# A change to a kernel

A Trainium2 kernel in raw Bass. Each change is traced through the code before it is run; then its result is given, and at the end why.

## The inputs

From the reference program:

~~~python
kernel_name = 'mk_perceiver_d1_seqx_r8_58e566'
~~~

The reference program's inputs, by name, type and shape:

~~~text
x: float32 [32, 64, 256]
ctx_2048: float32 [32, 1601, 256]
L0_xattn_wq: float32 [256, 256]
L0_xattn_bq: float32 [256]
L0_xattn_wkv: float32 [512, 256]
L0_xattn_bkv: float32 [512]
L0_xattn_wp: float32 [256, 256]
L0_xattn_bp: float32 [256]
L0_attn_x_proj_w: float32 [160, 256]
L0_attn_dt_proj_w: float32 [256, 128]
L0_attn_dt_proj_b: float32 [256]
L0_attn_A_log: float32 [256, 16]
L0_attn_D_param: float32 [256]
L0_ffn_gate_w: float32 [64, 256]
L0_ffn_w_gate: float32 [64, 96, 256]
L0_ffn_w_up: float32 [64, 96, 256]
L0_ffn_w_down: float32 [64, 256, 96]
~~~

## The kernel

This version passes the check below. Parts that the changes do not touch are left out, as marked.

~~~python
from contextlib import ExitStack
import numpy as np
import concourse.bass as bass
from concourse import mybir
F32 = mybir.dt.float32
F32R = mybir.dt.float32r
BF16 = mybir.dt.bfloat16
U32 = mybir.dt.uint32
ALU = mybir.AluOpType
ACT = mybir.ActivationFunctionType
AX = mybir.AxisListType
P = 128
B, N, D = 32, 64, 256
# ... lines 14 to 16 left out
TOK = B * N
PAIRS = TOK // P
HG = 8
STRIPS = 4
KT = (M + P - 1) // P
NS, R = 16, 128
E, TOPK, FF = 64, 8, 96
CAP = 2 * TOK * TOPK // E
CT = CAP // P
MAGIC = 12582912.0
EPS = 1e-5
STEPS = 4
SLOTS = STEPS * STRIPS
# ... lines 30 to 33 left out
ALL_STRIPS = PAIRS * SLOTS
CLEARS = 2 * SLOTS
Y_CLEARS = 16
XW = D + 2 * TOPK
# ... lines 38 to 43 left out
LAG = 4
LEAD = 6
OF = 4
# ... lines 47 to 66 stand in the diff
def in_flight(G):
    return [(G - 1 - k, k) for k in range(STRIPS) if 0 <= G - 1 - k < ALL_STRIPS]
def values_at(G):
    i, slot = divmod(G, SLOTS)
    if 2 <= slot <= 8 and i < PAIRS:
        return i, 1, slot - 2
    if slot >= 10 and i + 1 < PAIRS:
        return i + 1, 0, slot - 10
    if slot == 0 and 0 < i < PAIRS:
        return i, 0, len(V_UNITS) - 1
    return None
def small_at(G, place):
    i, slot = divmod(G, SLOTS)
    p = mixer_at(G)[0]
# ... lines 81 to 87 stand in the diff
            if 0 <= n < PAIRS * STEPS:
                jobs.append(("O", n))
# ... lines 90 to 95 stand in the diff
def jobs_at(G):
    turns = [("T", G, k) for k in range(STRIPS)] if 0 < G <= ALL_STRIPS else []
    v = [("V",) + values_at(G)] if values_at(G) else []
    keys = [("K", G + LEAD)] if G + LEAD < ALL_STRIPS else []
    if G % SLOTS in NO_VALUES:
# ... lines 101 to 104 left out
START = [("K", 0), ("K", 1), ("XQ", 0), ("K", 2), ("Q", 0), ("K", 3), ("K", 4), ("K", 5)]
JOBS = (START + [("V", 0, 0, unit) for unit in range(len(V_UNITS))]
        + [job for G in range(END) for job in jobs_at(G)])
# ... lines 108 to 119 left out
def part_at(G, at):
    i, slot = divmod(G, SLOTS)
    if slot not in at:
        return None
    ahead, c = at[slot]
    return (2 * i + ahead, c) if 2 * i + ahead < BATCHES else None
# ... lines 126 to 141 stand in the diff
    if isinstance(value, int) and value <= 0:
        return
    eng.wait_ge(sem, value)
class Chain:
    def __init__(self, eng, sem, turn, per, pause=None):
        self.eng, self.sem, self.base, self.per, self.n, self.pause = eng, sem, turn * per, per, 0, pause
    def __call__(self, ins):
        self.n += 1
        ins.then_inc(self.sem, 1)
        self.eng.wait_ge(self.sem, self.base + self.n)
    def carried(self, ins=None):
        if ins is not None:
            self(ins)
        self.n += 1
        self.eng.memset(self.pause, 0.0).then_inc(self.sem, 1)
    def end(self):
        assert self.n == self.per, self.n
def mixer_phase(nc, io, dram):
    with ExitStack() as ctx:
        def sb(name, shape, dt=F32):
            return ctx.enter_context(nc.sbuf_tensor("sb_" + name, shape, dt))
        def sem(name):
            return ctx.enter_context(nc.semaphore(name))
# ... lines 165 to 173 left out
        cols = sb("cols", [P, 2, DT])
# ... lines 175 to 181 left out
        before = sb("before", [P, P], BF16)
        ones = sb("ones", [P, P], BF16)
        iota_e = sb("iota_e", [P, E])
        pause, pause_q, pause_p = (sb(n, [P, 1]) for n in ("pause", "pause_q", "pause_p"))
        neg_half = sb("neg_half", [P, 1])
# ... lines 187 to 191 left out
        Q = [sb(f"Q{n}", [P, STRIPS, 2, 2, N]) for n in range(2)]
# ... lines 193 to 201 left out
        st = sb("st", [P, 64])
# ... lines 203 to 207 left out
        ln2T = sb("ln2T", [P, DT, P])
# ... lines 209 to 220 left out
        bx = sb("bx", [P, NS, P])
        wq_rows, wp_rows = (bx[:, n:n + 4, :].rearrange("p (k a) b -> p k (a b)", k=DT) for n in (4, 8))
        y = z
        x3 = x2
        row3 = sb("row3", [P, XW])
        ln3 = row3[:, 0:D]
        tokid = sb("tokid", [P, TOPK])
        none = sb("none", [P, 4 * XW])
        ln3T = oqT
        pr = sb("pr", [P, E])
        pr2 = sb("pr2", [P, E])
        sel = sb("sel", [P, E], BF16)
# ... lines 233 to 240 left out
        S = ctx.enter_context(nc.psum_tensor("S", [P, 2048], F32))
# ... lines 242 to 259 left out
        ring_full = sem("ring_full")
# ... lines 261 to 267 left out
        s_done = sem("s_done")
        max_done = sem("max_done")
        exp_done = sem("exp_done")
# ... lines 271 to 276 stand in the diff
        bc_out = sem("bc_out")
        b_in = sem("b_in")
        c_in = sem("c_in")
        x3_out = sem("x3_out")
        scattered = sem("scattered")
        idx_seen = sem("idx_seen")
        xe_clear = sem("xe_clear")
        none_up = sem("none_up")
# ... lines 285 to 291 stand in the diff
            (wkv_in[:], io["wkvT"].rearrange("(k p) o -> p k o", p=P)),
            (q_cols[:], io["bq"]), (k_cols[:], io["bk"]),
        )
        loads = (
# ... lines 296 to 299 left out
            (cols[:, 0, :], io["dtb"]), (cols[:, 1, :], io["Dp"]),
# ... lines 301 to 304 left out
        DTB, DP = range(2)
        scores_of = S[:].rearrange("p (c k) -> p c k", c=QUADS)[:, :, 0:CK]
        def step_of(n):
            j, s = divmod(n % SLOTS, STRIPS)
            return divmod(j, DT) + (s,)
        @block.sync
        def _(sp):
# ... lines 312 to 351 left out
            for G in range(END):
                i, slot = divmod(G, SLOTS)
# ... lines 354 to 357 left out
                if slot == 0 and cur:
                    deal_queries(i, 1)
                if slot == 12 and nxt:
# ... lines 361 to 363 left out
                elif G < CLEARS + Y_CLEARS:
                    clear_y(G - CLEARS)
                if slot == 0 and nxt:
                    sp.wait_ge(ring_full, full_at("XQ", i))
                    sp.dma_start(x_q[:], x_rows(i + 1)).then_inc(x_in, 16)
                if slot == 3 and 1 <= i <= PAIRS:
                    after(sp, dve_up, dve_at(i - 2, "X2"))
# ... lines 371 to 373 left out
                if m == 2 and p is not None:
                    sp.wait_ge(ring_free["dve"], free_at("xp", p))
                    sp.dma_start(dram["bc"], BCT[:]).then_inc(bc_out, 16)
                    sp.wait_ge(bc_out, 16 * (p + 1))
                    for part, landed in enumerate((b_in, c_in)):
# ... lines 379 to 386 stand in the diff
        @block.gpsimd
        def _(pool):
            pool.memset(ident[:], 0.0).then_inc(consts, 1)
# ... lines 390 to 392 left out
            pool.memset(neg_half[:], -0.5).then_inc(consts, 1)
            pool.iota(iota_e[:], [[1, E]], base=0, channel_multiplier=0,
                      allow_small_or_imprecise_dtypes=True).then_inc(consts, 1)
            pool.iota(base_e[:], [[CAP, E]], base=0, channel_multiplier=0,
# ... lines 397 to 410 left out
            def rstd_q(i):
                pool.wait_ge(var_up, i + 1)
                pool.tensor_tensor(st[:, 1:2], st[:, 0:1], neg_half[:], ALU.pow).then_inc(rstd_up, 1)
            def part_q(i):
# ... lines 415 to 419 left out
                pool.tensor_tensor(q_own[:], *of_heads, ALU.mult).then_inc(q_up, 1)
            def scan_input(p, unit):
                h, q = divmod(unit, NS // QS)
                if unit == 0:
                    pool.wait_ge(dve_up, dve_at(p, "U"))
                    pool.wait_ge(b_in, (p + 1) * 16)
                if h == 1:
                    pool.wait_ge(dve_y, p * UNITS + q + 1)
                mine = slice(q * QS, (q + 1) * QS)
                pool.tensor_tensor(bx[:, mine, :], u[:, h, :].unsqueeze(1).to_broadcast([P, QS, P]), BC[:, mine, :],
                                   ALU.mult).then_inc(pool_up, 1)
            def scatter(p, part):
                if p == 0 and part == 0:
                    pool.wait_ge(xe_clear, 16 * CLEARS)
                if part == 0:
                    pool.wait_ge(routed, p + 1)
                    pool.tensor_tensor(pause_p[:], neg_half[:], neg_half[:], ALU.add).then_inc(idx_seen, 1)
                    pool.wait_ge(idx_seen, p + 1)
                for t in range(part * TOPK // 4, (part + 1) * TOPK // 4):
                    pool.indirect_dma_start(
                        dram["xe"], bass.IndirectOffsetOnAxis(ap=sc_idx[:, t:t + 1], axis=0),
                        row3[:], None, bounds_check=E * CAP - 1, oob_is_err=False).then_inc(scattered, 16)
            rstd_q(0)
# ... lines 443 to 453 stand in the diff
                if prev and i < PAIRS:
                    for unit in range(UNITS // 2):
# ... lines 456 to 458 left out
                for part in range(4):
                    if ended and i != PAIRS:
                        scatter(i - 2, part)
                    if prev and i < PAIRS:
                        scan_input(i - 1, UNITS // 2 + part)
                if i == PAIRS:
                    for part in range(4):
                        scatter(i - 2, part)
            pool.wait_ge(scattered, 16 * TOPK * PAIRS)
        @block.tensor
        def _(pe):
            def take(*job):
                had = held_by(*job)
                if had is not None:
# ... lines 473 to 488 left out
            def q_mm(pair):
                W = take("Q", pair)
                pe.wait_ge(ring_free["dve"], free_at("XQ", pair))
# ... lines 492 to 517 left out
            def scores(n):
                half, g, s = step_of(n)
                if s == 0 and g == 0:
                    pe.wait_ge(q_in[half], 16 * QUADS * (n // SLOTS + 1))
# ... lines 522 to 538 left out
            def times_v(G):
                strips = in_flight(G)
                if G <= ALL_STRIPS:
                    pe.wait_ge(ring_free["act"], free_at("T", G, 0))
                    if (G - 1) % (2 * STRIPS) == 0:
                        pe.wait_ge(ring_free["dve"], free_at("V", (G - 1) // SLOTS, step_of(G - 1)[0], len(V_UNITS) - 1))
# ... lines 545 to 560 left out
            def turn_two(p, name, src, ready, value):
                W = take(name, p)
                pe.wait_ge(ready, value)
                for k in range(DT):
                    ins = pe.transpose(W[:, k * P:(k + 1) * P], src(k), ident[:])
                ins.then_inc(ring_full, 1)
            def rest(name, p):
# ... lines 568 to 575 left out
                if name == "ln2T":
                    turn_two(p, "ln2T", lambda k: ln2[:, k * P:(k + 1) * P], dve_up, dve_at(p, "LN2"))
                if name == "xp":
                    W = take("xp", p)
                    pe.wait_ge(ring_free["dve"], free_at("ln2T", p))
                    for k in range(DT):
                        pe.matmul(W[:, 0:P], xpT[:, k, 0:R], ln2T[:, k, :], start=(k == 0), stop=(k == DT - 1))
                    for k in range(DT):
                        ins = pe.matmul(W[0:2 * NS, P:2 * P], xpT[:, k, R:R + 2 * NS], ln2T[:, k, :],
# ... lines 585 to 589 left out
                    for h in range(DT):
                        ins = pe.matmul(W[:, h * P:(h + 1) * P], dpT[:, h * P:(h + 1) * P], dlT[:], start=True, stop=True)
                    ins.then_inc(ring_full, 1)
# ... lines 593 to 599 stand in the diff
                    for k in range(DT):
                        ins = pe.matmul(W[:, 0:E], ln3T[:, k, :], gateT[:, k, :], start=(k == 0), stop=(k == DT - 1))
# ... lines 602 to 608 stand in the diff
                h, q = divmod(unit, NS // QS)
                if unit == 0:
                    take("yT", LAST)
                W = ring[bank_of("yT", LAST)]
                pe.wait_ge(dve_y, LAST * UNITS + unit + 1)
                if q == 0:
                    pe.matmul(W[:, h * P:(h + 1) * P], y[:, h, :], ident[:], start=True, stop=False)
                for n in range(q * QS, (q + 1) * QS):
                    ins = pe.matmul(W[:, h * P:(h + 1) * P], bx[:, n, :], ident[:], start=False, stop=(n == NS - 1))
                if unit == UNITS - 1:
                    ins.then_inc(ring_full, 1)
                else:
                    ins.then_inc(y_mm, 1)
            turn_w(wq_rows, S, 1)
            pe.wait_ge(kv_in, 16 * len(kv_loads))
            for name, n in START:
                if name == "K":
                    k_mm(n)
                elif name == "XQ":
# ... lines 628 to 646 left out
            for G in range(END):
# ... lines 648 to 652 left out
                if G % SLOTS in NO_VALUES:
# ... lines 654 to 669 left out
                    small(G, 1)
                    if in_flight(G) and G <= ALL_STRIPS:
                        times_v(G)
# ... lines 673 to 681 stand in the diff
            def part_ctx(batch, c):
                act.wait_ge(ctx_in[c], 16 * (batch + 1))
                if batch > 0:
# ... lines 685 to 703 left out
            def soft(n):
# ... lines 705 to 707 left out
                slot = n % SLOTS
                act.activation(probs[n % 2][:].rearrange("p (c k) -> p c k", c=QUADS), scores_of, ACT.Exp, bias=negmax[:, slot:slot + 1],
                               accum_out=den[:, slot:slot + 1]).then_inc(exp_done, 1)
# ... lines 711 to 713 left out
                if s == 0 and n >= 2 * STRIPS:
                    act.wait_ge(ring_full, full_at("O", n // STRIPS - 2))
                act.activation(OT[n // STRIPS % 2][32 * s:32 * s + 32, :], O[32 * s:32 * s + 32, 0:P], ACT.Copy).then_inc(ot_up, 1)
# ... lines 717 to 723 stand in the diff
                    ins.then_inc(act_up, 1)
            act.wait_ge(kv_in, 16 * len(kv_loads))
            act.activation(wkv_hi[:], wkv_in[:], ACT.Copy).then_inc(wkv_hi_up, 1)
# ... lines 727 to 735 left out
            for G in range(END):
                p, m = mixer_at(G)
# ... lines 738 to 744 left out
                    turned(G, 0)
                    turned(G, 1)
                if part_at(G, PART_AT):
# ... lines 748 to 756 stand in the diff
                    act.wait_ge(dve_up, dve_at(p, "Z"))
                    act.activation(ez, negz, ACT.Exp).then_inc(act_up, 1)
                if strip and G % SLOTS not in NO_VALUES:
                    turned(G, 2)
                if m == 3 and p is not None:
                    act.wait_ge(dve_up, dve_at(p, "EZ"))
                    act.activation(lz, ez1, ACT.Ln).then_inc(act_up, 1)
                if strip:
# ... lines 765 to 774 stand in the diff
        @block.vector
        def _(dve):
            def scale_of(link, rows, s0):
                link(dve.tensor_reduce(st[:, s0:s0 + 1], rows, AX.X, ALU.max, apply_absolute_value=True))
                link(dve.tensor_scalar(st[:, s0:s0 + 1], st[:, s0:s0 + 1], 1.0 / 127.0, 1e-8, ALU.mult, ALU.max))
                link(dve.reciprocal(st[:, s0 + 1:s0 + 2], st[:, s0:s0 + 1]))
# ... lines 781 to 783 left out
            def rounded(link, out, rows, s0):
                link(dve.tensor_scalar(out, rows, st[:, s0 + 1:s0 + 2], MAGIC, ALU.mult, ALU.add))
                link(dve.tensor_scalar(out, out, MAGIC, 127.0, ALU.subtract, ALU.min))
                return dve.tensor_scalar(out, out, -127.0, st[:, s0:s0 + 1], ALU.max, ALU.mult)
            def moments(link, x, s0, bn0):
                link.carried(dve.bn_stats(st[:, bn0:bn0 + 6], x))
                link(dve.bn_aggr(st[:, bn0 + 6:bn0 + 8], st[:, bn0:bn0 + 6]))
                return dve.tensor_scalar(st[:, s0:s0 + 1], st[:, bn0 + 7:bn0 + 8], EPS, None, ALU.add)
            def bank(*job):
                return ring[bank_of(*job)]
            dve.memset(S[:, 512 * (QUADS - 1) + CK_LAST:512 * (QUADS - 1) + CK], LOWEST).then_inc(lowest, 1)
# ... lines 795 to 813 left out
            def moments_q(pair):
                link = Chain(dve, dve_q, pair, Q_LINKS, pause_q[:])
                dve.wait_ge(x_in, 16 * (pair + 1))
                moments(link, x_q[:], 0, 32).then_inc(var_up, 1)
# ... lines 818 to 824 left out
            def x_up(pair):
                dve.wait_ge(ring_full, full_at("XQ", pair))
                dve.tensor_copy(xqT[:].rearrange("p k t -> p (k t)"), bank("XQ", pair)[:, 0:D]).then_inc(ring_free["dve"], 1)
            def q_out(pair):
                dve.wait_ge(ring_full, full_at("Q", pair))
                after(dve, q_up, pair)
                for g in range(DT):
                    ins = dve.tensor_scalar(q_f[:, :, g, :], bank("Q", pair)[:, g * P:(g + 1) * P].rearrange("p (b n) -> p b n", b=2),
                                            q_cols[:, g:g + 1], DH ** -0.5, ALU.add, ALU.mult)
                ins.then_inc(ring_free["dve"], 1)
                dve.wait_ge(ring_free["dve"], free_at("Q", pair))
                dve.memset(pause_q[:], 0.0).then_inc(q_f_up, 1)
            def part_low(batch, c):
                dve.wait_ge(ctx_hi_up, batch * QUADS + c + 1)
                own = slice(c * CK, (c + 1) * CK)
                dve.tensor_tensor(ctx_lo[:, :, own], ctx_t[:, :, own], ctx_hi[:, :, own].bitcast(F32), ALU.subtract).then_inc(ctx_lo_up, 1)
            def v_up(pair, b, unit):
# ... lines 842 to 846 left out
                dve.tensor_copy(V[b][0:keys_in(tiles[-1]), tiles[0]:tiles[-1] + 1, :].rearrange("p t d -> p (t d)"),
                                bank("V", pair, b, unit)[0:keys_in(tiles[-1]), 0:len(tiles) * D]).then_inc(ring_free["dve"], 1)
            def strip_max(n):
                slot = n % SLOTS
                dve.wait_ge(s_done, n + 1)
                dve.tensor_reduce(negmax[:, slot:slot + 1], scores_of, AX.XY, ALU.max, negate=True).then_inc(max_done, 1)
            def norm_o(step):
# ... lines 854 to 858 left out
                dve.reciprocal(rd, den[:, STRIPS * j:STRIPS * (j + 1)]).then_inc(dve_o, 1)
                dve.wait_ge(dve_o, step + 1)
                dve.wait_ge(ring_full, full_at("O", step))
                for h in range(2):
                    rows = slice(h * N, (h + 1) * N)
                    ins = dve.tensor_tensor(
                        o_tok[b * N:(b + 1) * N, g * P:(g + 1) * P].rearrange("n (s h d) -> n s h d", h=2, d=DH)[:, :, h, :],
                        W[rows, 0:P].rearrange("n (s h d) -> n s h d", h=2, d=DH)[:, :, h, :],
                        rd[rows, :].unsqueeze(2).to_broadcast([N, STRIPS, DH]), ALU.mult)
                ins.then_inc(ring_free["dve"], 1)
            def copy_out(name, p, dst):
                dve.wait_ge(ring_full, full_at(name, p))
                dve.tensor_copy(dst, bank(name, p)[:, 0:D]).then_inc(ring_free["dve"], 1)
            def scan_unit(p, unit, link):
                h, q = divmod(unit, NS // QS)
                mine = bx[:, q * QS:(q + 1) * QS, :]
                dve.wait_ge(act_up, act_at(p, "AB" + UNIT_NAMES[unit]))
                link(dve.memset(abar[q].rearrange("p n (b t) -> p n b t", b=2)[:, :, :, 0:1], 0.0))
# ... lines 877 to 886 stand in the diff
                own = slice(q * QS, (q + 1) * QS)
                mine = bx[:, own, :]
                flat = mine.rearrange("p n t -> p (n t)")
                if unit == 0:
                    dve.wait_ge(dve_up, dve_at(LAST, "U"))
                    for k in range(DT):
                        dve.tensor_scalar(y[:, k, :], ln2T[:, k, :], cols[:, DP, k:k + 1], None, ALU.mult)
                    dve.wait_ge(b_in, (LAST + 1) * 16)
                if h == 1:
                    dve.wait_ge(y_mm, q + 1)
                dve.tensor_tensor(mine, u[:, h, :].unsqueeze(1).to_broadcast([P, QS, P]), BC[:, own, :], ALU.mult).then_inc(last_in, 1)
                dve.wait_ge(act_up, act_at(LAST, "AB" + UNIT_NAMES[unit]))
# ... lines 899 to 922 stand in the diff
                if m == 3:
                    W = bank("dt", p)
                    dve.wait_ge(ring_full, full_at("dt", p))
                    link(dve.tensor_scalar(z[:, 0, :], W[:, 0:P], cols[:, DTB, 0:1], None, ALU.add))
                    dve.tensor_scalar(z[:, 1, :], W[:, P:2 * P], cols[:, DTB, 1:2], None, ALU.add).then_inc(ring_free["dve"], 1)
                    dve.wait_ge(ring_free["dve"], free_at("dt", p))
                    up(dve.scalar_tensor_tensor(negz, z[:], -1.0, z[:], ALU.mult, ALU.min))
                if m == 13:
                    after(dve, x3_out, 16 * p)
# ... lines 932 to 938 stand in the diff
                    dve.wait_ge(act_up, act_at(p, "PROBS"))
                    link(dve.reciprocal(st[:, 26:27], st[:, 25:26]))
                    link.carried(dve.tensor_scalar(pr[:], pr[:], st[:, 26:27], None, ALU.mult))
# ... lines 942 to 948 stand in the diff
                    link(dve.tensor_tensor(oq[:], o_tok[:], bv_row[:], ALU.add))
                    up(quantise(link, oq[:], oq[:], 4))
                if m == 1:
                    dve.wait_ge(xr_in, 16 * (p + 1))
                    link(dve.tensor_tensor(x_res[:], x_res[:], bp_row[:], ALU.add))
                    if p == LAST:
                        early_route.append(route_begin(LAST - 1))
                    after(dve, x3_out, 16 * p)
                    dve.wait_ge(ring_full, full_at("proj", p))
                    dve.tensor_tensor(x2[:], bank("proj", p)[:, 0:D], x_res[:], ALU.add).then_inc(ring_free["dve"], 1)
                    dve.wait_ge(ring_free["dve"], free_at("proj", p))
                    up(dve.bn_stats(st[:, 40:46], x2[:]))
                    dve.wait_ge(dve_up, dve_at(p, "X2"))
                    link.carried()
                    link(dve.bn_aggr(st[:, 46:48], st[:, 40:46]))
                    up(dve.tensor_scalar(st[:, 8:9], st[:, 47:48], EPS, None, ALU.add))
                    dve.wait_ge(pool_up, pool_at(p, "R2"))
                    up(dve.tensor_scalar(ln2[:], x2[:], st[:, 46:47], st[:, 9:10], ALU.subtract, ALU.mult))
                if m == 2:
                    after(dve, bc_out, 16 * p)
                    if p == LAST:
                        route_end(LAST - 1, early_route[0])
                    W = bank("xp", p)
                    dve.wait_ge(ring_full, full_at("xp", p))
                    link(dve.tensor_copy(dlT[:], W[:, 0:P]))
                    dve.tensor_copy(BCT[:], W[0:2 * NS, P:2 * P]).then_inc(ring_free["dve"], 1)
                if m == 3:
                    dve.wait_ge(act_up, act_at(p, "EXPZ"))
                    up(dve.tensor_scalar(ez1, ez, 1.0, None, ALU.add))
                    dve.wait_ge(dve_up, dve_at(p, "EZ"))
                    link(dve.scalar_tensor_tensor(negz, ez1, 1.0, ez, ALU.subtract, ALU.subtract))
                    dve.wait_ge(act_up, act_at(p, "LNZ"))
                    link(dve.tensor_tensor(negz, lz, negz, ALU.subtract))
                    link(dve.scalar_tensor_tensor(dt_[:], z[:], 0.0, negz, ALU.max, ALU.add))
                    up(dve.tensor_tensor(u[:], dt_[:], ln2T[:], ALU.mult))
# ... lines 984 to 993 stand in the diff
                    W = bank("pos", p)
                    dve.wait_ge(ring_full, full_at("pos", p))
# ... lines 996 to 1001 stand in the diff
                                                ALU.mult, accum_out=slot_[:, t:t + 1])
            def route_begin(p):
                link = Chain(dve, dve_r, p, ROUTE_LINKS)
# ... lines 1005 to 1009 left out
            def route_end(p, link):
                link(dve.scalar_tensor_tensor(pos, idx, -float(CAP), slot_, ALU.mult, ALU.add))
                link(dve.tensor_scalar(ok, pos, float(CAP), None, ALU.is_lt))
                link(dve.tensor_tensor(scores_all[:, bass.ds(p * TOPK, TOPK)], top[:], ok, ALU.mult))
                link(dve.tensor_scalar(row3[:, D:D + TOPK], idx, 1.0, None, ALU.add))
                link(dve.tensor_scalar(row3[:, D + TOPK:XW], tokid[:], float(p * P * TOPK), None, ALU.add))
                link(dve.tensor_scalar(out_, ok, -float(2 * E * CAP), float(2 * E * CAP), ALU.mult, ALU.add))
                dve.tensor_tensor(out_, out_, slot_, ALU.add).then_inc(dve_r, 1)
                dve.wait_ge(dve_r, p * ROUTE_LINKS + ROUTE_LINKS)
# ... lines 1019 to 1025 left out
            dve.tensor_tensor(wkv_lo[:], wkv_in[:], wkv_hi[:].bitcast(F32), ALU.subtract).then_inc(wkv_lo_up, 1)
# ... lines 1027 to 1034 left out
            for name, n in START:
                if name == "XQ":
                    x_up(0)
                if name == "Q":
# ... lines 1039 to 1047 left out
            for G in range(END):
                i, slot = divmod(G, SLOTS)
                p, m = mixer_at(G)
                mix, nxt = p is not None, i + 1 < PAIRS
                v = values_at(G)
                for job in small_at(G, 0) if slot in FREED_FIRST else []:
                    if job[0] == "O":
                        norm_o(job[1])
                    if job[0] == "oqT":
# ... lines 1057 to 1103 stand in the diff
        def sb(name, shape, dt=F32):
            return ctx.enter_context(nc.sbuf_tensor("sb_" + name, shape, dt))
        def sem(name):
            return ctx.enter_context(nc.semaphore(name))
        X3_AT = E // 2
# ... lines 1109 to 1114 left out
        place = sb("place", [P, CT])
# ... lines 1116 to 1126 left out
        G = ctx.enter_context(nc.psum_tensor("G", [P, CAP], F32))
        U = ctx.enter_context(nc.psum_tensor("U", [P, CAP], F32))
# ... lines 1129 to 1157 left out
        def _(sp):
# ... lines 1159 to 1171 left out
            for e in range(E):
# ... lines 1173 to 1175 left out
                if e == X3_AT:
                    sp.dma_start(dram["x3_sb"][:], dram["x3"].rearrange("(i p) d -> p i d", p=P)).then_inc(dram["x3_in"], 16)
                load_d(e)
        @block.gpsimd
        def _(pool):
# ... lines 1181 to 1192 left out
            for n in range(DEEP):
                pool.wait_ge(y_out[n], rows_out(E))
# ... lines 1195 to 1264 left out
        def _(dve):
            def split(e):
                dve.wait_ge(w_hi_up, e + 1)
                dve.tensor_tensor(w_lo[e % 2][:], wgu[e % 2][:], w_hi[e % 2][:].bitcast(F32), ALU.subtract).then_inc(w_lo_up, 1)
# ... lines 1269 to 1272 left out
            def split_down(e):
# ... lines 1274 to 1276 left out
                dve.tensor_tensor(hid_lo[e % 2][:], hid[:], hid_hi[e % 2][:].bitcast(F32), ALU.subtract).then_inc(down_lo_up, 1)
            def find_places(e):
                dve.wait_ge(x_in[e % 2], in_count(e))
                dve.scalar_tensor_tensor(match[:], xg[e % 2][:, :, D:D + TOPK], float(e + 1), xg[e % 2][:, :, D + TOPK:XW],
                                         ALU.is_equal, ALU.mult).then_inc(match_up, 1)
                dve.wait_ge(match_up, e + 1)
                dve.tensor_reduce(place[:], match[:], AX.X, ALU.add).then_inc(place_sum, 1)
# ... lines 1284 to 1286 left out
                dve.tensor_scalar(places[e % PLACES][:], place[:], float(NO_PLACE), None, ALU.add).then_inc(places_up, 1)
# ... lines 1288 to 1290 left out
            for e in range(E):
# ... lines 1292 to 1294 left out
                dve.tensor_tensor(hid[:], U[0:FF, :], sg[:], ALU.mult).then_inc(hid_up, 1)
# ... lines 1296 to 1300 left out
def combine_phase(nc, io, dram, out):
    with ExitStack() as ctx:
        def sb(name, shape, dt=F32):
            return ctx.enter_context(nc.sbuf_tensor("sb_" + name, shape, dt))
        def sem(name):
            return ctx.enter_context(nc.semaphore(name))
# ... lines 1307 to 1353 left out
        def _(sp):
# ... lines 1355 to 1365 left out
            for n in range(DEEP):
                sp.wait_ge(o_out[n], 16 * (PAIRS // DEEP))
        @block.vector
        def _(dve):
            dve.wait_ge(dram["x3_in"], 16)
            for i in range(PAIRS):
                n, turn = i % DEEP, i // DEEP + 1
                dve.wait_ge(y_in[n], 16 * turn)
                for t in range(HERE):
                    dve.scalar_tensor_tensor(acc[:, i, :], rows[n][:, t, :], score(i, t), acc[:, i, :],
                                             ALU.mult, ALU.add).then_inc(acc_up, 1)
                    dve.wait_ge(acc_up, i * STEPS_HERE + t + 1)
                dve.wait_ge(sum_up, i + 1)
                dve.tensor_tensor(acc[:, i, :], summed[i % 2][:], acc[:, i, :], ALU.add).then_inc(acc_up, 1)
def perceiver(nc, ins, out):
    with ExitStack() as ctx:
        dram = {
            "bc": nc.dram_tensor("bc_scratch", (2 * NS, P), F32).ap(),
            "x3": nc.dram_tensor("x3_scratch", (TOK, D), F32).ap(),
            "xe": nc.dram_tensor("xe_scratch", (E * CAP, XW), F32).ap(),
            "y": nc.dram_tensor("y_scratch", (TOK * TOPK, D), F32).ap(),
            "scores_sb": ctx.enter_context(nc.sbuf_tensor("scores_all", [P, PAIRS * TOPK], F32)),
# ... lines 1388 to 1393 left out
def laid_out(inputs):
    a = {k: np.asarray(v) for k, v in inputs.items()}
    def cols(v):
# ... lines 1397 to 1417 left out
    arrays, ins = {}, {}
# ... lines 1419 to 1421 left out
        ins[name] = nc.dram_tensor(name, a.shape, mybir.dt.from_np(a.dtype), kind="ExternalInput").ap()
# ... lines 1423 to 1426 left out
~~~

## The check

Each version is built for the chip and then run in the instruction-level simulator with its race detector on. The run must end, and the outputs must be finite and agree with the reference within bounds. A version can fail by a data race, a semaphore race, a deadlock, NaN or inf, wrong values, a read of memory that it has not written, or a refusal by the build. The simulator fills memory that was never written with NaN and refuses most reads of bytes that still belong to an earlier tile.

## Change 1, to the kernel above

~~~diff
--- before.py
+++ after.py
@@ -47,20 +47,27 @@
 BATCHES = B
 PART_AT = {1: (1, 0), 2: (1, 1), 3: (1, 2), 4: (1, 3), 7: (2, 0), 8: (2, 1), 10: (2, 2), 11: (2, 3)}
 LOAD_AT = {2: (2, 0), 3: (2, 1), 4: (2, 2), 5: (2, 3), 8: (3, 0), 9: (3, 1), 11: (3, 2), 12: (3, 3)}
-END = SLOTS * (PAIRS + 1) + LAG
+LATE = 2
+END = SLOTS * (PAIRS + 1) + LAG + LATE
 FREED_FIRST = (5, 10)
 LAST = PAIRS - 1
 MIX = {(4, 0): ["O3"], (5, 0): ["oqT"], (5, 1): ["proj"], (6, 0): ["ln2T"], (6, 1): ["xp"], (7, 0): ["dt"],
-       (9, 0): ["XQ"], (9, 2): ["Q"], (10, 0): ["O0"], (14, 0): ["O1"], (1, 0): ["yT"],
-       (2, 0): ["O2", "ln3T"], (2, 1): ["logits"], (3, 2): ["pos"]}
+       (9, 0): ["XQ"], (9, 2): ["Q"], (10, 0): ["O0"], (14, 0): ["O1"], (2, 0): ["O2"], (3, 0): ["yT"],
+       (4, 1): ["ln3T"], (4, 2): ["logits"], (5, 2): ["pos"]}
+LATE_NAMES = ("yT", "ln3T", "logits", "pos")
 QS = NS // 4
 UNITS = 2 * NS // QS
-FIRST_DECAY = 4
-SUMMED_LATE = (0, 1, 2)
+UNIT_AT = (5, 6, 8, 9, 11, 12, 13, 14)
 def mixer_at(G):
     i, slot = divmod(G, SLOTS)
     p, m = (i - 1, slot - LAG) if slot >= LAG else (i - 2, slot - LAG + SLOTS)
     return (p, m) if 0 <= p < PAIRS else (None, m)
+def late_at(G):
+    p, m = mixer_at(G - LATE)
+    return (p, m) if m > 12 else (None, m)
+def unit_at(G, ahead=0):
+    p, m = mixer_at(G)
+    return (p, UNIT_AT.index(m + ahead)) if p is not None and m + ahead in UNIT_AT else (None, None)
 def group(n, k):
     first = sum(WIDTHS[(n + 1 + j) % STRIPS] for j in range(k))
     return range(first, first + WIDTHS[(n + 1 + k) % STRIPS])
@@ -81,7 +88,7 @@
     jobs = []
     names = MIX.get((slot, place), [])
     if i == PAIRS and slot in (3, 4) and place == 0:
-        names = ["O3"] if slot == 3 else []
+        names = ["yT", "O3"] if slot == 3 else []
     for name in names:
         if name in ("O0", "O1", "O2", "O3"):
             n = (i if name in ("O0", "O1") else i - 1) * STEPS + int(name[1])
@@ -90,6 +97,9 @@
         elif name in ("XQ", "Q"):
             if i + 1 < PAIRS:
                 jobs.append((name, i + 1))
+        elif name in LATE_NAMES:
+            if late_at(G)[0] is not None:
+                jobs.append((name, late_at(G)[0]))
         elif p is not None:
             jobs.append((name, p))
     return jobs
@@ -126,16 +136,18 @@
 def multiplied_at(n, t):
     return next(n + 1 + k for k in range(STRIPS) if t in group(n, k))
 UNIT_NAMES = [f"{u // 4}{u % 4}" for u in range(8)]
-DVE_ORDER = (["OQ", "X2", "V2", "LN2", "Z", "EZ", "U"] + ["S" + u for u in UNIT_NAMES] + ["V3", "LN3", "LOGITS", "SEL"])
+DVE_ORDER = ["OQ", "X2", "V2", "LN2", "Z", "EZ", "U"]
+SCAN_ORDER = ["S" + u for u in UNIT_NAMES]
+LATE_ORDER = ["V3", "LN3", "LOGITS", "SEL"]
 ACT_ORDER = ["EXPZ", "LNZ"] + ["AB" + u for u in UNIT_NAMES] + ["PROBS"]
 POOL_ORDER = ["R2"] + ["BX" + u for u in UNIT_NAMES] + ["R3"]
 Q_LINKS = 9
-B_LINKS, ROUTE_LINKS = 58, 9
+B_LINKS, ROUTE_LINKS = 54, 9
 def in_order(order):
     def at(i, name):
         return i * len(order) + order.index(name) + 1
     return at
-dve_at, act_at, pool_at = (in_order(o) for o in (DVE_ORDER, ACT_ORDER, POOL_ORDER))
+dve_at, scan_at, routed_at, act_at, pool_at = (in_order(o) for o in (DVE_ORDER, SCAN_ORDER, LATE_ORDER, ACT_ORDER, POOL_ORDER))
 def keys_in(t):
     return min(P, MC - t * P)
 def after(eng, sem, value):
@@ -271,6 +283,8 @@
         pv_done = sem("pv_done")
         ot_up = sem("ot_up")
         dve_up = sem("dve_up")
+        scan_up = sem("scan_up")
+        late_up = sem("late_up")
         act_up = sem("act_up")
         pool_up = sem("pool_up")
         routed = sem("routed")
@@ -285,7 +299,8 @@
         y_clear = sem("y_clear")
         y_mm = sem("y_mm")
         last_in = sem("last_in")
-        dve_w, dve_q, dve_o, dve_b, dve_y, dve_r = (sem(f"dve_{n}") for n in ("w", "q", "o", "b", "y", "r"))
+        dve_w, dve_q, dve_o, dve_y, dve_r = (sem(f"dve_{n}") for n in ("w", "q", "o", "y", "r"))
+        dve_b = [sem(f"dve_b{n}") for n in range(2)]
         block = ctx.enter_context(nc.Block())
         wq_load = (wq_rows, io["wq"].rearrange("(k p) i -> p k i", p=P))
         kv_loads = (
@@ -379,8 +394,9 @@
                         own = slice(part * NS, (part + 1) * NS)
                         sp.dma_start(BC[:, own, :].rearrange("p n t -> p (n t)"),
                                      dram["bc"][own, :].rearrange("n t -> (n t)").partition_broadcast(P)).then_inc(landed, 16)
+                p, m = late_at(G)
                 if m == 13 and p is not None:
-                    sp.wait_ge(dve_up, dve_at(p, "LN3"))
+                    sp.wait_ge(late_up, routed_at(p, "LN3"))
                     sp.dma_start(dram["x3"][bass.ds(p * P, P), :], x3[:]).then_inc(x3_out, 16)
             sp.wait_ge(x3_out, 16 * PAIRS)
             sp.wait_ge(y_clear, 16 * Y_CLEARS)
@@ -443,11 +459,11 @@
             part_q(0)
             for i in range(PAIRS + 2):
                 ended, prev, nxt = i >= 2, 1 <= i <= PAIRS, i + 1 < PAIRS
-                if ended:
-                    pool.wait_ge(dve_up, dve_at(i - 2, "V3"))
-                    pool.tensor_tensor(st[:, 17:18], st[:, 16:17], neg_half[:], ALU.pow).then_inc(pool_up, 1 if i - 2 < LAST else 1 + UNITS)
                 if nxt:
                     rstd_q(i + 1)
+                if ended:
+                    pool.wait_ge(late_up, routed_at(i - 2, "V3"))
+                    pool.tensor_tensor(st[:, 17:18], st[:, 16:17], neg_half[:], ALU.pow).then_inc(pool_up, 1 if i - 2 < LAST else 1 + UNITS)
                 if prev:
                     pool.wait_ge(dve_up, dve_at(i - 1, "V2"))
                     pool.tensor_tensor(st[:, 9:10], st[:, 8:9], neg_half[:], ALU.pow).then_inc(pool_up, 1)
@@ -593,7 +609,7 @@
                 if name == "yT" and p < LAST:
                     turn_two(p, "yT", lambda k: y[:, k, :], dve_y, (p + 1) * UNITS)
                 if name == "ln3T":
-                    turn_two(p, "ln3T", lambda k: row3[:, k * P:(k + 1) * P], dve_up, dve_at(p, "LN3"))
+                    turn_two(p, "ln3T", lambda k: row3[:, k * P:(k + 1) * P], late_up, routed_at(p, "LN3"))
                 if name == "logits":
                     W = take("logits", p)
                     pe.wait_ge(ring_free["dve"], free_at("ln3T", p))
@@ -602,7 +618,7 @@
                     ins.then_inc(ring_full, 1)
                 if name == "pos":
                     W = take("pos", p)
-                    pe.wait_ge(dve_up, dve_at(p, "SEL"))
+                    pe.wait_ge(late_up, routed_at(p, "SEL"))
                     pe.matmul(W[:, 0:E], before[:], sel[:], start=True, stop=True)
                     pe.matmul(W[:, E:2 * E], ones[:], sel[:], start=True, stop=True).then_inc(ring_full, 1)
             def last_sums(unit):
@@ -673,9 +689,9 @@
                 if G + LEAD < ALL_STRIPS:
                     k_mm(G + LEAD)
                 small(G, 1 if G % SLOTS in NO_VALUES else 2)
-                p, m = mixer_at(G)
-                if p == LAST and 0 <= m - FIRST_DECAY - 1 < UNITS:
-                    last_sums(m - FIRST_DECAY - 1)
+                p, unit = unit_at(G)
+                if p == LAST:
+                    last_sums(unit)
         @block.scalar
         def _(act):
             act.preload_act_table_set("natural_log_exp_and_others")
@@ -717,7 +733,10 @@
             def decay(p, unit, part):
                 h, q = divmod(unit, NS // QS)
                 if part == 0:
-                    act.wait_ge(dve_up, dve_at(p, "U" if h == 0 else "S" + UNIT_NAMES[unit - 4]))
+                    if h == 0:
+                        act.wait_ge(dve_up, dve_at(p, "U"))
+                    else:
+                        act.wait_ge(scan_up, scan_at(p, "S" + UNIT_NAMES[unit - 4]))
                 for n in range(part * QS // 2, (part + 1) * QS // 2):
                     ins = act.activation(abar[q][:, n, :], dt_[:, h, :], ACT.Exp, scale=A[:, h, q * QS + n:q * QS + n + 1])
                 if part == 1:
@@ -748,9 +767,9 @@
                     part_ctx(*part_at(G, PART_AT))
                 if strip and G % SLOTS in NO_VALUES:
                     turned(G, 2)
-                scanned = p is not None and 0 <= m - FIRST_DECAY < UNITS
-                if scanned:
-                    decay(p, m - FIRST_DECAY, 0)
+                scanned = unit_at(G, 1)
+                if scanned[0] is not None:
+                    decay(*scanned, 0)
                 if G < ALL_STRIPS:
                     soft(G)
                 if m == 3 and p is not None:
@@ -765,10 +784,11 @@
                     turned(G, 3)
                 if G + LEAD < ALL_STRIPS:
                     k_up(G + LEAD)
-                if scanned:
-                    decay(p, m - FIRST_DECAY, 1)
+                if scanned[0] is not None:
+                    decay(*scanned, 1)
+                p, m = late_at(G)
                 if m == 14 and p is not None:
-                    act.wait_ge(dve_up, dve_at(p, "LOGITS"))
+                    act.wait_ge(late_up, routed_at(p, "LOGITS"))
                     act.wait_ge(ring_free["dve"], free_at("logits", p))
                     act.activation(pr[:], pr2[:], ACT.Exp, bias=st[:, 24:25], accum_out=st[:, 25:26])\
                        .then_inc(act_up, 1)
@@ -877,10 +897,10 @@
                 dve.wait_ge(pool_up, pool_at(p, "BX" + UNIT_NAMES[unit]))
                 flat = mine.rearrange("p n t -> p (n t)")
                 dve.tensor_tensor_scan(flat, abar[q].rearrange("p n t -> p (n t)"), flat, 0.0,
-                                       ALU.mult, ALU.add).then_inc(dve_up, 1)
+                                       ALU.mult, ALU.add).then_inc(scan_up, 1)
                 if unit == 0:
                     dve.wait_ge(c_in, (p + 1) * 16)
-                dve.wait_ge(dve_up, dve_at(p, "S" + UNIT_NAMES[unit]))
+                dve.wait_ge(scan_up, scan_at(p, "S" + UNIT_NAMES[unit]))
                 link(dve.tensor_tensor(mine, mine, BC[:, NS + q * QS:NS + (q + 1) * QS, :], ALU.mult))
             def last_unit(unit):
                 h, q = divmod(unit, NS // QS)
@@ -899,24 +919,29 @@
                 dve.memset(abar[q].rearrange("p n (b t) -> p n b t", b=2)[:, :, :, 0:1], 0.0).then_inc(last_in, 1)
                 dve.wait_ge(last_in, 2 * unit + 2)
                 dve.tensor_tensor_scan(flat, abar[q].rearrange("p n t -> p (n t)"), flat, 0.0,
-                                       ALU.mult, ALU.add).then_inc(dve_up, 1)
+                                       ALU.mult, ALU.add).then_inc(scan_up, 1)
                 if unit == 0:
                     dve.wait_ge(c_in, (LAST + 1) * 16)
-                dve.wait_ge(dve_up, dve_at(LAST, "S" + UNIT_NAMES[unit]))
+                dve.wait_ge(scan_up, scan_at(LAST, "S" + UNIT_NAMES[unit]))
                 dve.tensor_tensor(mine, mine, BC[:, NS + q * QS:NS + (q + 1) * QS, :], ALU.mult).then_inc(dve_y, 1)
             def sum_unit(p, unit, link):
                 h, q = divmod(unit, NS // QS)
-                mine = bx[:, q * QS:(q + 1) * QS, :]
-                link(dve.tensor_tensor(mine[:, 0:2, :], mine[:, 0:2, :], mine[:, 2:4, :], ALU.add))
-                link(dve.tensor_tensor(mine[:, 0, :], mine[:, 0, :], mine[:, 1, :], ALU.add))
-                if q == 0:
-                    dve.scalar_tensor_tensor(y[:, h, :], ln2T[:, h, :], cols[:, DP, h:h + 1], mine[:, 0, :], ALU.mult, ALU.add)\
-                       .then_inc(dve_y, 1)
+                if q % 2 == 0:
+                    return
+                both = bx[:, (q - 1) * QS:q * QS, :]
+                link(dve.tensor_tensor(both, both, bx[:, q * QS:(q + 1) * QS, :], ALU.add))
+                link(dve.tensor_tensor(both[:, 0:2, :], both[:, 0:2, :], both[:, 2:4, :], ALU.add))
+                link(dve.tensor_tensor(both[:, 0, :], both[:, 0, :], both[:, 1, :], ALU.add))
+                if q == 1:
+                    dve.scalar_tensor_tensor(y[:, h, :], ln2T[:, h, :], cols[:, DP, h:h + 1], both[:, 0, :], ALU.mult, ALU.add)\
+                       .then_inc(dve_y, 2)
                 else:
-                    dve.wait_ge(dve_y, p * UNITS + unit)
-                    dve.tensor_tensor(y[:, h, :], y[:, h, :], mine[:, 0, :], ALU.add).then_inc(dve_y, 1)
+                    dve.wait_ge(dve_y, p * UNITS + unit - 1)
+                    dve.tensor_tensor(y[:, h, :], y[:, h, :], both[:, 0, :], ALU.add).then_inc(dve_y, 2)
             def up(ins):
                 ins.then_inc(dve_up, 1)
+            def up_late(ins):
+                ins.then_inc(late_up, 1)
             def rest_a(p, m, link):
                 if m == 2:
                     copy_out("ln2T", p, ln2T[:].rearrange("p k t -> p (k t)"))
@@ -932,7 +957,7 @@
                     dve.wait_ge(ring_full, full_at("yT", p))
                     dve.tensor_tensor(x3[:], bank("yT", p)[:, 0:D], x2[:], ALU.add).then_inc(ring_free["dve"], 1)
                     dve.wait_ge(ring_free["dve"], free_at("yT", p))
-                    up(moments(link, x3[:], 16, 48))
+                    up_late(moments(link, x3[:], 16, 48))
                 if m == 14:
                     copy_out("ln3T", p, ln3T[:].rearrange("p k t -> p (k t)"))
                 if m == 15:
@@ -942,7 +967,7 @@
                     link.carried(dve.max(top[:], pr[:]))
                     link.carried(dve.max_index(topi[:], top[:], pr[:]))
                     link(dve.match_replace(pr2[:], top[:], pr[:], -1.0))
-                    up(dve.tensor_scalar(sel[:], pr2[:], 0.0, None, ALU.is_lt))
+                    up_late(dve.tensor_scalar(sel[:], pr2[:], 0.0, None, ALU.is_lt))
             def rest_b(p, m, link):
                 if m == 0:
                     dve.wait_ge(ring_free["dve"], free_at("O", p * STEPS + 3))
@@ -984,10 +1009,10 @@
                 if m == 13:
                     dve.wait_ge(pool_up, pool_at(p, "R3"))
                     after(dve, scattered, 16 * TOPK * p)
-                    up(dve.tensor_scalar(ln3, x3[:], st[:, 54:55], st[:, 17:18], ALU.subtract, ALU.mult))
+                    up_late(dve.tensor_scalar(ln3, x3[:], st[:, 54:55], st[:, 17:18], ALU.subtract, ALU.mult))
                 if m == 14:
                     dve.wait_ge(ring_full, full_at("logits", p))
-                    up(dve.tensor_reduce(st[:, 24:25], bank("logits", p)[:, 0:E], AX.X, ALU.max, negate=True))
+                    up_late(dve.tensor_reduce(st[:, 24:25], bank("logits", p)[:, 0:E], AX.X, ALU.max, negate=True))
                     dve.tensor_copy(pr2[:], bank("logits", p)[:, 0:E]).then_inc(ring_free["dve"], 1)
             def rest_c(p, m, link):
                 if m == 15:
@@ -996,6 +1021,7 @@
                     link(dve.tensor_tensor(slotv[:], W[:, 0:E], base_e[:], ALU.add))
                     dve.tensor_tensor(base_e[:], W[:, E:2 * E], base_e[:], ALU.add).then_inc(ring_free["dve"], 1)
             early_route = []
+            links = {}
             idx, slot_, pos, ok, out_ = (topf[:, n, :] for n in range(5))
             def find_slot(t):
                 return dve.scalar_tensor_tensor(junk[:, t, :], iota_e[:], idx[:, t:t + 1], slotv[:], ALU.is_equal,
@@ -1057,47 +1083,52 @@
                         copy_out("oqT", p, oqT[:].rearrange("p k t -> p (k t)"))
                 if G < ALL_STRIPS:
                     strip_max(G)
-                if m == 0:
-                    link = Chain(dve, dve_b, p, B_LINKS, pause[:]) if mix else None
+                if mix and m == 0:
+                    links[p] = Chain(dve, dve_b[p % 2], p // 2, B_LINKS, pause[:])
+                lp, lm = late_at(G)
+                up_p, unit = unit_at(G)
                 for job in small_at(G, 0) if slot not in FREED_FIRST else []:
                     if job[0] == "O":
                         norm_o(job[1])
                 if slot == 9 and nxt:
                     x_up(i + 1)
-                if mix and m < 15:
-                    rest_a(p, m, link)
+                if lp is not None and lm < 14:
+                    rest_a(lp, lm, links[lp])
+                if mix and m < 13:
+                    rest_a(p, m, links[p])
                 if v:
                     v_up(*v)
                 if slot == 8 and 2 <= i < PAIRS:
                     route_end(i - 2, route_link)
-                if mix and m == 15:
-                    rest_a(p, m, link)
-                if mix:
-                    rest_b(p, m, link)
-                    if p == LAST and 0 <= m - FIRST_DECAY - 1 < UNITS:
-                        last_unit(m - FIRST_DECAY - 1)
-                    elif 0 <= m - FIRST_DECAY - 1 < UNITS:
-                        scan_unit(p, m - FIRST_DECAY - 1, link)
-                        if m - FIRST_DECAY - 1 not in SUMMED_LATE:
-                            sum_unit(p, m - FIRST_DECAY - 1, link)
+                if lp is not None and lm >= 14:
+                    rest_a(lp, lm, links[lp])
+                if lp is not None:
+                    rest_b(lp, lm, links[lp])
+                if lp is not None and i == PAIRS:
+                    rest_c(lp, lm, links[lp])
+                if mix and m < 13:
+                    rest_b(p, m, links[p])
+                if up_p == LAST:
+                    last_unit(unit)
+                elif up_p is not None:
+                    scan_unit(up_p, unit, links[up_p])
+                    sum_unit(up_p, unit, links[up_p])
                 if slot == 6 and 2 <= i < PAIRS:
                     route_link = route_begin(i - 2)
                 if slot == 9 and nxt:
                     q_out(i + 1)
                 if part_at(G, PART_AT):
                     part_low(*part_at(G, PART_AT))
-                if mix:
-                    if p < LAST and m - FIRST_DECAY - 1 in SUMMED_LATE:
-                        sum_unit(p, m - FIRST_DECAY - 1, link)
-                    rest_c(p, m, link)
+                if lp is not None and i != PAIRS:
+                    rest_c(lp, lm, links[lp])
                 if slot == 1 and nxt:
                     q_link = moments_q(i + 1)
                 if slot == 2 and nxt:
                     norm_q(i + 1, q_link)
                 if slot == 4 and nxt:
                     round_q(q_link)
-                if mix and m == 15 and p < LAST:
-                    link.end()
+                if lp is not None and lm == 15 and lp < LAST:
+                    links[lp].end()
             route_end(PAIRS - 1, route_begin(PAIRS - 1))
 def expert_phase(nc, io, dram):
     with ExitStack() as ctx:
~~~

### Trace

1. The hunks, in order.
- Constants: `LATE = 2`, `END` +2, `MIX` moves yT/ln3T/logits/pos to slots 3–5, `UNIT_AT`, `late_at`, `unit_at`.
- `small_at`: at `i == PAIRS`, slot 3, place 0 becomes `["yT", "O3"]`; late names take `late_at`.
- Orders: `dve_up` split into `dve_up`, `scan_up`, `late_up`; `B_LINKS` 58 to 54.
- Semaphores: two new ones, and `dve_b` becomes two by pair parity.
- SP: the x3 store moves to late 13.
- Pool: `rstd_q(i + 1)` goes ahead of R3.
- PE: ln3T and pos waits; `last_sums` by `unit_at`.
- ACT: decay waits on `scan_up`, one slot ahead of its unit; PROBS moves late.
- DVE: scan and last units; `sum_unit` adds two quarters at once; `up_late`; the loop is reordered, with `rest_c` early when `i == PAIRS`.

2. Index functions. TOK = 2048, so PAIRS = 16, SLOTS = 16, LAST = 15. `late_at(G)` gives m = 13, 14, 15 at slots 3, 4, 5, with p = i − 2. For p = 15 these are G = 275, 276, 277, and `END` = 16·17 + 4 + 2 = 278 covers them. Units 0..7 fall on m = 5, 6, 8, 9, 11, 12, 13, 14; unit 7 of pair 15 is at i = 17, slot 2, before yT at slot 3. This closes.

3. Chain counts. The old `sum_unit` linked 2 × 8 = 16 times; the new one links 3 × 4 = 12 times. 58 − 4 = 54 matches. Pair p opens at slot 4 of i = p + 1 and ends at slot 5 of i = p + 2, while p + 1 opens at slot 4 there, so two chains overlap. `dve_b[p % 2], p // 2` keeps them on separate semaphores.

4. `dve_y`. Does `.then_inc(dve_y, 2)` satisfy its readers? Unit 1 gives 8p + 2, and unit 3 waits 8p + 3 − 1 = 8p + 2 and gives 8p + 4. Unit 5 gives 8p + 6; unit 7 waits 8p + 6 and gives 8p + 8. Pool at h = 1 waits 8p + q + 1: q = 0 and 1 are met at 8p + 2, after quarters 0 and 1 are summed, and q = 2 and 3 at 8p + 4. Pool overwrites no quarter still in use.

5. `scan_up`, `pool_up`, `act_up`. Unit 4's decay waits S00, the last reader of `abar[0]`. Pool's order is R3(i − 2), R2(i − 1), BX units, as in `POOL_ORDER`; the final R3 adds 1 + 8 for LAST, which has no Pool BX. ACT issues AB units up to m = 13 (slot 1), PROBS at slot 4, and the next EXPZ at slot 7, so the order holds. `rstd_q` before R3 fits DVE, which does `moments_q` at slot 1 and V3 at slot 3.

6. Aliases. `x3 = x2`: pair p + 1 writes x2 at slot 5 behind `after(dve, x3_out, 16 * p)`, which covers pair p's store from slot 3. `ln3T = oqT`: DVE waits the full logits bank at slot 4 before it copies oqT at slot 5, so the matmul has finished reading. `y = z`: yT is consumed at slot 3 and z is written at slot 7. All close.

7. Ring order in a middle trip. `ring_free["dve"]` is one counter, raised by 1 per freed job, and `free_at(job)` names a value of it. The body of `free_at` is left out; `JOBS` is built from `jobs_at`, so the natural reading is the job's ordinal in that list. Then DVE must free in list order. In the old slot 2, `["O2", "ln3T"]` agreed with DVE's `norm_o` before `rest_a`. In the new slot 4 at i = 8, DVE frees O3, V, ln3T, logits: places 0, 1, 2 with V after place 0, as the older slots 5 and 6 also do. In slot 5 it frees oqT, V, proj, pos, with `rest_c` after `rest_b`. These agree.

8. Ring order at i = 16, slot 3 (G = 259). `names = ["yT", "O3"]` gives ("yT", 14) and then ("O", 63). Does DVE free them in that order? The loop first runs `for job in small_at(G, 0) if slot not in FREED_FIRST else []: if job[0] == "O": norm_o(job[1])`; slot 3 is not in `(5, 10)`. Only afterwards comes `if lp is not None and lm < 14: rest_a(lp, lm, links[lp])`, which handles yT. So O3 is freed first and yT second, opposite to the list. No cycle forms: yT and O3 are filled by PE without needing each other freed.

9. Consequence, with numbers. Let the counter be k − 1 before both jobs, so `free_at("yT", 14)` = k and `free_at("O", 63)` = k + 1. `norm_o(63)` ends with `ins.then_inc(ring_free["dve"], 1)`, giving k. Then `dve.tensor_tensor(x3[:], bank("yT", p)[:, 0:D], x2[:], ALU.add)` is issued, due to give k + 1. The next line, `dve.wait_ge(ring_free["dve"], free_at("yT", p))`, asks only for k, which O3's increment already supplies. `moments` then issues `dve.bn_stats(st[:, bn0:bn0 + 6], x)` on x3, with no other wait between. Does DVE program order save it? The Trainium skill, on VectorE, says that the drain between two operations does not make a same-engine read-after-write safe without a semaphore. The write and read of x3 are therefore unordered. A PE `take` guarded by yT's count likewise asks only for a count that O3's increment already supplies.

10. Slot 5 at i = 16 (G = 261). `MIX` puts proj at place 1 and pos at place 2. DVE runs `if lp is not None and i == PAIRS: rest_c(lp, lm, links[lp])` before `rest_b(p, m, links[p])`, so pos(14) is freed before proj(15). With `free_at("proj", 15)` = j, pos supplies j. The wait after `dve.tensor_tensor(x2[:], bank("proj", p)...)` is met before that add ends, and `up(dve.bn_stats(st[:, 40:46], x2[:]))` reads x2 unordered. The early `rest_c` has its data: `SEL` is issued in `rest_a` ahead of it, and PE needs nothing later to fill pos. The printed lines of `rest_c` do not wait on pos's own count, so no hang shows.

11. Last trip. Pair 15's yT bank is taken by `last_sums(0)` at i = 16, slot 9. The jobs before it in the list end with dt at slot 7, and no K, V, O or XQ job remains, so the early take keeps list order. At i = 17 only late jobs remain, and logits at slot 4, then pos at slot 5, are freed as listed.

12. Weighing. The counts, aliases and split semaphores hold for pairs in the steady state. At i = 16 two pairs of jobs are freed in the reverse of their listed order on one counter, the first at G = 259, where x3 is read by `bn_stats` behind a wait that O3's free already meets. The wait value is met by a determinate increment of the same engine, so the expected report is unordered memory accesses, not an ambiguous semaphore or a hang. The remaining doubt is the unprinted body of `free_at`. The forecast is a data race on x3 first, with x2 as the second.

Verdict before the run: it fails with a data race (chance of passing: 9 in 100).

### Result

The version failed with a data race.

~~~text
RaceCondition: Single-core race (core 0)
READ(sb_x2) without proper synchronization with prior op WRITE(sb_x2) which is DVE instruction #2580, but this READ is only synchronized with DVE instructions through #2579.
Prior Instruction I-30929 : DVE TensorTensor wait:S[ring_full]>=1731 out=[dt.float32@sb_x2_set:[[256, 128], [1, 256]]] in=[dt.float32@W2_set:[[512, 128], [1, 256]], dt.float32@sb_x2_set:[[256, 128], [1, 256]]] op=AluOpType.add  update:S[ring_free_dve]++1
Current Instruction I-30931 : DVE BNStats wait:S[ring_free_dve]>=451 out=[dt.float32@sb_st_set+48:[[64, 128], [1, 6]]] in=[dt.float32@sb_x2_set:[[256, 128], [1, 256]]]  update:S[dve_b0]++1
~~~

## Trying a fix

Steps 8 and 9 found it: the writer takes `W2` plus `sb_x2` (`x3`), and the reader fills `st` from 48 on `dve_b0`, so this is pair 14's yT behind `ring_free_dve>=451`. Step 10's proj/pos slip needs the same cure: list both in DVE's order.

~~~diff
--- before.py
+++ after.py
@@ -89,5 +89,7 @@
     names = MIX.get((slot, place), [])
     if i == PAIRS and slot in (3, 4) and place == 0:
-        names = ["yT", "O3"] if slot == 3 else []
+        names = ["O3", "yT"] if slot == 3 else []
+    if i == PAIRS and slot == 5 and place > 0:
+        names = MIX[(slot, 3 - place)]
     for name in names:
         if name in ("O0", "O1", "O2", "O3"):
~~~

At G = 259 the list becomes O3, yT; at G = 261 it becomes oqT, pos, proj. Each is the order in which DVE frees, so the waits count the right adds. PE now waits for `SEL` before proj, but DVE issues `SEL` before it needs proj, so no cycle shows. `route_begin` still follows `rest_c`. The remaining risk is the left-out `small` and `jobs_at` lines, and a later fault in the last trips. Chance of passing: 85 in 100.

The patched version passed the check.

The run confirms that the patched version passes in the simulator; it was not run on a chip. The patch cures the fault: each wait again needs its own job's increment. The pos/proj hunk was not tested alone. At `i == PAIRS` PE gives up filling yT ahead of O3 and proj ahead of pos, so proj now stands behind the `SEL` wait. For yT and O3, DVE's calls might be reordered instead; that was not run.

## Why change 1 failed

A wait for a count orders a read only behind the increments that it had to count, and behind what is ordered before them. The rule comes from the code and the message; the body of `free_at` is left out. Before the change, yT stood alone at slot 1. At `i == PAIRS`, O3 and pos shared slot 3, at places 0 and 2, which is the order in which DVE freed them, and proj was at slot 5. A chip could be harmed too: the Trainium skill's VectorE page reports stale same-engine reads measured on trn2.

The trace in hindsight. The forecast was right. Step 9 decided it, from the reversed order found in step 8, and the message shows the pair of instructions it named.

Steps 7 to 10 rested on the unprinted `free_at`, read as list order; the results support that reading. The closing remark of step 9 on a PE `take` rests on left-out lines and was not shown by the run.

The second fault, pos freed before proj in step 10, is not in the printed message. The patched version lists pos before proj there, which matches DVE's order, so it does not have it.

To carry over. When jobs share one completion counter and a change moves any of them, compare the listed order with the order in which the engine frees them, especially in a special-cased trip such as `i == PAIRS`. If they differ, a wait for one job can be met by another's increment.
